# Sharing the copies of the transposed activations between the scalar and vector engines, with a later destination-column write and a faster attention add

A Trainium2 kernel in raw Bass, reviewed for correctness before it was run.

## The reference

~~~python
import numpy as np
import jax
import jax.numpy as jnp
def _softmax(x, axis=-1):
    return jax.nn.softmax(x, axis=axis)
def _gelu(x):
    return jax.nn.gelu(x, approximate=True)
def _silu(x):
    return jax.nn.silu(x)
def _sigmoid(x):
    return jax.nn.sigmoid(x)
def _layernorm(x, axis=-1, eps=1e-05):
    m = jnp.mean(x, axis=axis, keepdims=True)
    v = jnp.var(x, axis=axis, keepdims=True)
    return (x - m) / jnp.sqrt(v + eps)
def _scatter_add(tgt, idx, src, axis=0):
    return tgt.at[idx].add(src)
def _segment_sum(src, seg, n):
    return jax.ops.segment_sum(src, seg, n)
kernel_name = 'mk_prb_d1_jaxref_r8_32df17'
def setup_inputs(seed: int=0):
    np.random.seed(seed)
    _w = jnp.asarray
    def _L0_attn_setup():
        import jax, jax.numpy as jnp
        import numpy as np
        EMBED_DIM = 128
        NUM_HEADS = 8
        NUM_POINTS = 4
        B, N = (4, 1024)
        key = jax.random.key(seed)
        ks = jax.random.split(key, 8)
        C, H, P = (EMBED_DIM, NUM_HEADS, NUM_POINTS)
        sc = 1.0 / np.sqrt(C)
        x = jax.random.normal(ks[0], (B, N, C), dtype=jnp.float32)
        W_off = jax.random.normal(ks[1], (C, H * P * 2), dtype=jnp.float32) * sc
        b_off = jax.random.normal(ks[2], (H * P * 2,), dtype=jnp.float32) * 0.1
        W_attn = jax.random.normal(ks[3], (C, H * P), dtype=jnp.float32) * sc
        b_attn = jax.random.normal(ks[4], (H * P,), dtype=jnp.float32) * 0.1
        W_out = jax.random.normal(ks[5], (C, C), dtype=jnp.float32) * sc
        b_out = jax.random.normal(ks[6], (C,), dtype=jnp.float32) * 0.1
        return {'x': x, 'W_off': W_off, 'b_off': b_off, 'W_attn': W_attn, 'b_attn': b_attn, 'W_out': W_out, 'b_out': b_out}
    _L0_attn_in = _L0_attn_setup()
    def _L0_ffn_setup():
        import jax, jax.numpy as jnp
        import numpy as np
        B, S, DIM = (2, 256, 128)
        HID = 256
        E, NSH, TOPK = (8, 2, 2)
        def _ffn(x, w1, w2, w3):
            return jax.nn.silu(x @ w1.T) * (x @ w3.T) @ w2.T
        key = jax.random.key(seed)
        ks = jax.random.split(key, 8)
        sc = 0.02
        return {'x': jax.random.normal(ks[0], (B, S, DIM), jnp.float32), 'router_w': jax.random.normal(ks[1], (E, DIM), jnp.float32) * sc, 'expert_bias': jnp.zeros((E,), jnp.float32), 'w1': jax.random.normal(ks[2], (E, HID, DIM), jnp.float32) * sc, 'w3': jax.random.normal(ks[3], (E, HID, DIM), jnp.float32) * sc, 'w2': jax.random.normal(ks[4], (E, DIM, HID), jnp.float32) * sc, 'sw1': jax.random.normal(ks[5], (NSH, HID, DIM), jnp.float32) * sc, 'sw3': jax.random.normal(ks[6], (NSH, HID, DIM), jnp.float32) * sc, 'sw2': jax.random.normal(ks[7], (NSH, DIM, HID), jnp.float32) * sc}
    _L0_ffn_in = _L0_ffn_setup()
    _d = {'L0_attn_x': _L0_attn_in['x'], 'L0_attn_W_off': _L0_attn_in['W_off'], 'L0_attn_b_off': _L0_attn_in['b_off'], 'L0_attn_W_attn': _L0_attn_in['W_attn'], 'L0_attn_b_attn': _L0_attn_in['b_attn'], 'L0_attn_W_out': _L0_attn_in['W_out'], 'L0_attn_b_out': _L0_attn_in['b_out'], 'L0_ffn_router_w': _L0_ffn_in['router_w'], 'L0_ffn_expert_bias': _L0_ffn_in['expert_bias'], 'L0_ffn_w1': _L0_ffn_in['w1'], 'L0_ffn_w3': _L0_ffn_in['w3'], 'L0_ffn_w2': _L0_ffn_in['w2'], 'L0_ffn_sw1': _L0_ffn_in['sw1'], 'L0_ffn_sw3': _L0_ffn_in['sw3'], 'L0_ffn_sw2': _L0_ffn_in['sw2']}
    _x0 = _d['L0_attn_x']
    _d['L0_attn_x'] = jax.random.normal(jax.random.fold_in(jax.random.key(seed), 1), (8, 1024, 128), dtype=_x0.dtype)
    del _x0
    return _d
def reference(L0_attn_x, L0_attn_W_off, L0_attn_b_off, L0_attn_W_attn, L0_attn_b_attn, L0_attn_W_out, L0_attn_b_out, L0_ffn_router_w, L0_ffn_expert_bias, L0_ffn_w1, L0_ffn_w3, L0_ffn_w2, L0_ffn_sw1, L0_ffn_sw3, L0_ffn_sw2):
    def _L0_attn_ref(x, W_off, b_off, W_attn, b_attn, W_out, b_out):
        import jax, jax.numpy as jnp
        import numpy as np
        EMBED_DIM = 128
        NUM_HEADS = 8
        NUM_POINTS = 4
        B, N = (4, 1024)
        Bx, Nx, C = x.shape
        H, P = (NUM_HEADS, NUM_POINTS)
        off = (x @ W_off + b_off).reshape(Bx, Nx, H, P, 2)
        w = jax.nn.softmax((x @ W_attn + b_attn).reshape(Bx, Nx, H, P), axis=-1)
        idx = off[..., 0].astype(jnp.int32)
        idx = jnp.where(idx < 0, idx + C, idx)
        idx = jnp.clip(idx, 0, C - 1)
        x0 = x[:, 0, :]
        g = jnp.take_along_axis(x0, idx.reshape(Bx, -1), axis=1).reshape(Bx, Nx, H, P)
        s = jnp.sum(g * w, axis=(2, 3))
        out = jnp.broadcast_to(s[..., None], (Bx, Nx, C))
        return out @ W_out + b_out
    def _L0_ffn_ref(x, router_w, expert_bias, w1, w3, w2, sw1, sw3, sw2):
        import jax, jax.numpy as jnp
        import numpy as np
        B, S, DIM = (2, 256, 128)
        HID = 256
        E, NSH, TOPK = (8, 2, 2)
        def _ffn(x, w1, w2, w3):
            return jax.nn.silu(x @ w1.T) * (x @ w3.T) @ w2.T
        bs, sl, d = x.shape
        xf = x.reshape(-1, d)
        shared = jnp.zeros_like(xf)
        for i in range(sw1.shape[0]):
            shared = shared + _ffn(xf, sw1[i], sw2[i], sw3[i])
        logits = xf @ router_w.T + expert_bias
        rw, sel = jax.lax.top_k(logits, TOPK)
        rw = jax.nn.softmax(rw.astype(jnp.float32), axis=-1).astype(x.dtype)
        onehot = jax.nn.one_hot(sel, E, dtype=x.dtype)
        combine = jnp.einsum('tk,tke->te', rw, onehot)
        def body(acc, ew):
            e1, e3, e2, cw = ew
            acc = acc + cw[:, None] * _ffn(xf, e1, e2, e3)
            return (acc, None)
        out, _ = jax.lax.scan(body, jnp.zeros_like(xf), (w1, w3, w2, combine.T))
        out = out + shared
        return out.reshape(bs, sl, -1)
    x = L0_attn_x
    xn = _layernorm(x, axis=-1)
    x = x + _L0_attn_ref(xn, L0_attn_W_off, L0_attn_b_off, L0_attn_W_attn, L0_attn_b_attn, L0_attn_W_out, L0_attn_b_out) + _L0_ffn_ref(xn, L0_ffn_router_w, L0_ffn_expert_bias, L0_ffn_w1, L0_ffn_w3, L0_ffn_w2, L0_ffn_sw1, L0_ffn_sw3, L0_ffn_sw2)
    return x
_drawn_inputs = setup_inputs
def setup_inputs(seed=0):
    import zlib
    import numpy as np
    out = dict(_drawn_inputs(seed))
    spreads = {'L0_ffn_expert_bias': (0.0, 0.8)}
    factors = {'L0_attn_b_attn': 5.415,
     'L0_attn_b_out': 4.513,
     'L0_ffn_router_w': 8.0,
     'L0_ffn_w1': 8.0,
     'L0_ffn_w3': 8.0,
     'L0_ffn_w2': 8.0,
     'L0_ffn_sw1': 8.0,
     'L0_ffn_sw3': 8.0,
     'L0_ffn_sw2': 8.0}
    for name, (base, spread) in spreads.items():
        noise = np.random.default_rng([zlib.crc32(name.encode()), seed]).standard_normal(out[name].shape)
        drawn = base * np.exp(spread * noise) if base else spread * noise
        out[name] = jnp.asarray(drawn.astype(out[name].dtype))
    for name, factor in factors.items():
        out[name] = (out[name] * factor).astype(out[name].dtype)
    return out
~~~

## The kernel before

This version passed the check below.

Parts that the change does not touch are left out, as marked.

~~~python
from contextlib import ExitStack
import numpy as np
import concourse.bass as bass
from concourse import mybir
ALU = mybir.AluOpType
ACT = mybir.ActivationFunctionType
AX = mybir.AxisListType
F32 = mybir.dt.float32
F16 = mybir.dt.float16
I32 = mybir.dt.int32
I16 = mybir.dt.int16
U32 = mybir.dt.uint32
P = 128
BATCH, SEQ = 8, 1024
TOK = BATCH * SEQ
NT = TOK // P
BLK = 512
TPB = BLK // P
NB = TOK // BLK
TPS = SEQ // P
HEADS, POINTS = 8, 4
HP = HEADS * POINTS
E, NSH, HID = 8, 2, 256
NE = E + NSH
CHOICES = 2
PROJ = 2 * HP + E
NQ = 8
RING = 4
RUNS = [(0, 1, 8), (1, 7, 8), (1, 2, 7), (2, 6, 8), (2, 3, 6), (3, 5, 8), (3, 4, 5), (4, 5, 8), (5, 7, 8), (5, 6, 7), (6, 7, 8)]
PAIRS = [(u, v) for u, lo, hi in RUNS for v in range(lo, hi)]
NPAIR = len(PAIRS)
NEWS = [set(PAIRS[g]) - set(PAIRS[g - 1]) for g in range(1, NPAIR)]
assert len(set(PAIRS)) == NPAIR == E * (E - 1) // 2 and all(len(n) == 1 for n in NEWS)
COMER = [None] + [min(n) for n in NEWS]
EXTRAS = NPAIR - 1
TILES = NT
MAIN_STEPS = TILES // 2
XTILES = (EXTRAS + 1) // 2
STEPS = MAIN_STEPS + XTILES
SLOTS = TILES * P
ROWW = 137
CW, DEST = 128, 136
UNROLL = 8
FIELD = 3
PER_WORD = 5
HALF = 3
PER_LOAD = 5
WORDS = -(-TILES // PER_WORD)
XS = 4096.0
WS = 64.0
EPS = 1e-5
LO16, HI16 = 16, 8
GRP = 8
NG = HP // GRP
W1, W3, W2 = 0, HID, 2 * HID
WCOL = 3 * HID
UNITS = TOK // BLK * NSH * 2
ROUND = 8
PARTS = [(0, 2), (2, 5), (5, 10), (10, 16)]
PART_OF = [k for k, (lo, hi) in enumerate(PARTS) for _ in range(lo, hi)]
ROOT_AT = {1: 1, 2: 4, 3: 9}
FOURTH_FROM = 11
CSUM_BLOCK = 8
ATT = 4
APAIRS = NT // 2
GAP_UNIT, SEG_UNIT, TAB_UNIT, TABLE_UNIT, LOGIT_UNIT, SIZE_UNIT = 3, 6, 10, 12, 12, 14
SPREAD_UNIT = UNITS - 4
REG_LOAD = 4
PACE_FROM, PACE = 9, 50
ADDS = 2
AHEAD, OUT_SEMS = 8, 8
EXTRA_FROM = 8
class Job:
    def __init__(self, t=None, i=None):
        self.t, self.i = t, i
        self.main = t is not None
        self.step = t // 2 if self.main else MAIN_STEPS + i
        self.turns = not self.main or t % 2 == 0
        self.experts = 2 if self.main else min(2, EXTRAS - 2 * i)
        self.cols = self.experts * HID
JOBS = ([Job(t=t) for t in range(EXTRA_FROM)] + [Job(i=i) for i in range(XTILES)]
        + [Job(t=t) for t in range(EXTRA_FROM, TILES)])
NJOB = len(JOBS)
TURN_ORDER = [job.step for job in JOBS if job.turns]
for n, step in enumerate(TURN_ORDER):
    for job in JOBS:
        if job.step == step:
            job.turn = n
for q, job in enumerate(JOBS):
    job.place = q
FIRST_OF_TURN = [min(q for q in range(NJOB) if JOBS[q].turn == n) for n in range(STEPS)]
WRITE_AT = [min(n for n in range(AHEAD, STEPS) if FIRST_OF_TURN[n - AHEAD + 1] >= TPB * (i + 1) // ADDS + 3) for i in range(NB)]
LAST_EXTRA = max(job.place for job in JOBS if not job.main)
LAST_OF_TURN = [max(q for q in range(NJOB) if JOBS[q].turn == n) for n in range(STEPS)]
def comes_back(a):
    return max([g for g in range(a) if COMER[a] in PAIRS[g]], default=-1)
def constants():
    p = np.arange(P)
# ... lines 99 to 113 left out
    wide = lambda v: np.broadcast_to(v[None, :], (P, len(v)))
    return {
        "ident": np.eye(P, dtype=f16),
        "before": (p[:, None] < p[None, :]).astype(f16),
        "ones": np.ones((P, P), f16),
        "low_sel": (p[:, None] % LO16 == b_of[None, :]).astype(f16),
        "high_mask": (p[:, None] // LO16 == a_of[None, :]).astype(f16),
        "same_gather": (h_of[:, None] == g_of[None, :]).astype(f16),
        "from_last": wide(E - np.arange(E)).astype(f32),
        "tile_start": (P * p[:, None]).astype(f32),
        "pair_step": np.broadcast_to(pair_step[None], (P, 2 + 2 * E, NPAIR)).astype(f16),
        "away": away,
        "pack": pack,
        "dest": token.astype(np.int32),
        "ones32": np.ones((P, P), f32),
    }
def past(t, k):
    return not isinstance(t, int) or t >= k
def pipeline(eng, total, unroll, peel, parts, begin=lambda g: None):
    last = max(lag for lag, _ in parts)
    full = total // unroll
    for s in range(unroll * peel):
        if s % unroll == 0:
            begin(s // unroll)
        for lag, part in parts:
            if s >= lag:
                part((s - lag) // unroll, (s - lag) % unroll)
    if peel < full:
        with eng.Fori(peel, full) as g:
            begin(g)
            for r in range(unroll):
                for lag, part in parts:
# ... lines 146 to 162 left out
def layer_kernel(nc, x, wall, wproj, bproj, w_out, b_out, const, out, sorted_rows, y_rows):
    with ExitStack() as ctx:
        def sb(name, shape, dt):
            return ctx.enter_context(nc.sbuf_tensor(name, shape, dt))
        def sem(name):
            return ctx.enter_context(nc.semaphore(name))
        pAB = ctx.enter_context(nc.psum_tensor("pAB", [P, 4, 512], F32))
        pA, pB = pAB[:, 0:2, :], pAB[:, 2:4, :]
        pY = ctx.enter_context(nc.psum_tensor("pY", [P, 2, 512], F32))
        pV = ctx.enter_context(nc.psum_tensor("pV", [P, 2, 512], F32))
        base = sb("base", [P, NT, P], F32)
        rows = sb("rows", [P, NT, ROWW], I32)
        xT = sb("xT", [P, NB, 2, BLK], F16)
# ... lines 176 to 237 left out
        attn_all = sb("attn_all", [P, NT], F32)
        xr = rows[:].rearrange("p (r k) w -> p r k w", k=2)
        xrT = hotT[:].rearrange("p i c -> p (i c)").rearrange("p (r k s c) -> p r k s c", r=RING, k=2, s=2)
        xe = proj[:].bitcast(I32).rearrange("p t c -> p (t c)")[:, 0:EXTRAS * ROWW].rearrange("p (a w) -> p a w", w=ROWW)
        yt = xT[:].bitcast(F32).rearrange("p i s (t c) -> p (i s t) c", c=P)
        spread = hot_row[:, 0:TILES * 2 * E].rearrange("p (t m) -> p t m", m=2 * E)
        sides = early[:, 512:1536].rearrange("p (t k e) -> p t k e", k=2, e=E)
# ... lines 245 to 249 left out
        tsel = small[:].rearrange("p r c -> p (r c)").bitcast(F16).rearrange("p (g c) -> p g c", g=BATCH * 2)
        rows16 = rows[:].bitcast(F16)
        rows32 = rows[:].bitcast(F32)
        xr16 = xr.bitcast(F16)
        xr32 = xr.bitcast(F32)
# ... lines 255 to 260 left out
        first_in = sem("first_in")
        const_in = sem("const_in")
        w_split_hi = sem("w_split_hi")
        w_split = sem("w_split")
        w2_ready = sem("w2_ready")
        wp_hi = sem("wp_hi")
        share_set = sem("share_set")
        small_split = sem("small_split")
        pool_go = sem("pool_go")
        stats_done = sem("stats_done")
        dv = sem("dv")
        var_ready = sem("var_ready")
        root_ready = sem("root_ready")
        scaled = sem("scaled")
        xs_ready = sem("xs_ready")
        xs_fourth = sem("xs_fourth")
        rows_hi = sem("rows_hi")
        rows_lo = sem("rows_lo")
        turned = sem("turned")
        xt_ready = sem("xt_ready")
        proj_done = sem("proj_done")
        proj_read = sem("proj_read")
        meta_init = sem("meta_init")
        scratch_free = sem("scratch_free")
        gap_ready = sem("gap_ready")
        choice_ready = sem("choice_ready")
        gap_exp = sem("gap_exp")
        cw_pair = sem("cw_pair")
        cw_part = sem("cw_part")
        cw_ready = sem("cw_ready")
        seg_ready = sem("seg_ready")
# ... lines 292 to 355 left out
        def _(sp):
            for q in range(NQ):
                sp.dma_start(base_blk[:, NB // NQ * q:NB // NQ * (q + 1), :],
                             x_blk[NB // NQ * q:NB // NQ * (q + 1)].rearrange("i p w -> p i w")).then_inc(x_in[q], 16)
                if q == NQ // 2 - 1:
                    for r in range(2):
                        sp.dma_start(wraw[:, r, 0:W2], wall[r, :, 0:W2]).then_inc(w_in[r], 16)
            for dst, src in [(wo[:], w_out), (bo_raw[:], b_out.broadcast_to([P, P]))] + [(c[k][:], const[k]) for k in const if k != "ident"]:
                sp.dma_start(dst, src).then_inc(const_in, 16)
            for r in range(2):
                sp.dma_start(second[:, :, r, :], wall[r, :, W2:WCOL].rearrange("p (h c) -> p h c", h=2)).then_inc(w2_ready, 16)
# ... lines 367 to 382 left out
            sp.wait_ge(sorted_in, 16 * NT)
            for n, step in enumerate(TURN_ORDER):
                if n >= AHEAD:
                    sp.wait_ge(d_turn, n + 1 - AHEAD)
                if step < MAIN_STEPS:
                    sp.dma_start(xr[:, step], sorted_steps[step]).then_inc(d_in[n % AHEAD], 16)
                else:
                    if step == MAIN_STEPS:
                        sp.wait_ge(hot_ready, BATCH)
                        sp.wait_ge(aw_ready, 2 * BATCH)
                        sp.wait_ge(extras_ready, 1)
                    for a in range(2 * (step - MAIN_STEPS) + 1, min(2 * (step - MAIN_STEPS) + 2, EXTRAS) + 1):
                        load_extra(a, d_in[n % AHEAD])
                for i in range(NB):
                    if n == WRITE_AT[i]:
                        write_block(i)
            sp.wait_ge(out_done, 16 * NB)
        @block.tensor
        def _(pe):
            def turn(g, r):
                i = 4 * g + r
                pe.wait_ge(rows_lo, i + 1)
                if past(i, 2):
                    pe.wait_ge(xt_ready, i - 1)
                for bank, off in ((pA, 0), (pB, P)):
                    for j in range(TPB):
                        mm = pe.matmul(bank[:, r % 2, j * P:(j + 1) * P],
                                       rows16[:, bass.ds(TPB * i + j, 1), off:off + P].rearrange("p o c -> p (o c)"),
                                       c["ident"][:], start=True, stop=True)
                mm.then_inc(turned, 1)
            def project(g, r):
                i = 4 * g + r
                pe.wait_ge(xt_ready, i + 1)
                if past(i, 2):
                    pe.wait_ge(proj_read, i - 1)
                for j in range(TPB):
                    for m, (s, w) in enumerate(((0, 0), (0, 1), (1, 0), (1, 1))):
                        mm = pe.matmul(pV[:, r % 2, j * PROJ:(j + 1) * PROJ],
                                       xT[:, bass.ds(i, 1), s, j * P:(j + 1) * P].rearrange("p o c -> p (o c)"),
                                       wp[:, w, :], start=(m == 0), stop=(m == 3))
                mm.then_inc(proj_done, 1)
                if i == CSUM_BLOCK:
                    pe.wait_ge(const_in, 16 * n_const)
                    pe.matmul(pY[:, 1, 0:P], c["ones32"][:], wo[:], start=True, stop=True).then_inc(csum_done, 1)
            pe.wait_ge(small_split, 1)
            pipeline(pe, NB, 4, 4, [(0, turn), (1, project)])
            def routing_products(g, u):
                n = ROUND * g + u
# ... lines 431 to 451 left out
            def first_products(b, u):
                n, x, h = 8 * b + u, (u // 2) % 2, u % 2
                if past(n, 2):
                    pe.wait_ge(hf_done, n - 1)
                xi = lambda s: xT[:, bass.ds(2 * b + u // 4, 1), s, :].rearrange("p o c -> p (o c)")
                for bank, col in ((pA, W1), (pB, W3)):
                    w = slice(col + h * P, col + (h + 1) * P)
                    pe.matmul(bank[:, u % 2, :], whi[:, x, w], xi(0), start=True, stop=False)
# ... lines 460 to 512 left out
            FIRST, SECOND = 2, 4
            FIRST_LEAD = SECOND - FIRST + 1
# ... lines 515 to 546 left out
            def spread_sides():
                pe.wait_ge(spread_ready, 1)
                pe.wait_ge(y_read, NB)
                for b in range(2):
                    mm = pe.matmul(pY[:, b, :], c["ones"][:], spread.rearrange("p t m -> p (t m)")[:, b * BLK:(b + 1) * BLK],
# ... lines 552 to 592 left out
            def r_second(g, r):
# ... lines 594 to 599 left out
                if q >= 2:
                    pe.wait_ge(d_y, q - 1)
                else:
                    pe.wait_ge(y_read, NB)
                for k in range(job.experts):
                    o = pY[:, q % 2, k * P:(k + 1) * P]
                    for h in range(2):
                        c0 = (2 * k + h) * P
                        if job.main:
                            w = second_weight(job.t, k, h)
                        else:
                            w = second[:, h, NSH + COMER[2 * job.i + k + 1], :]
                        mm = pe.matmul(o, hbuf[:, q % 4, c0:c0 + P], w, start=(h == 0), stop=(h == 1))
# ... lines 613 to 617 left out
            load_experts(0)
            pipeline(pe, NJOB, UNROLL, NJOB // UNROLL, [(0, r_turn), (SECOND, r_second), (FIRST, r_first)])
        @block.scalar
        def _(act):
# ... lines 622 to 624 left out
                act.wait_ge(w_in[r], 16 * (g + 1))
                nc.scalar.activation(whi[:, bass.ds(2 * g + r, 1), 0:W2].rearrange("p o c -> p (o c)"),
                                     wraw[:, r, 0:W2], ACT.Copy, scale=WS).then_inc(w_split_hi, 1)
            def root(k):
                part = slice(TPB * PARTS[k][0], TPB * PARTS[k][1])
                act.wait_ge(var_ready, k + 1)
                nc.scalar.activation(st[:, 5, part], st[:, 4, part], ACT.Sqrt).then_inc(root_ready, 1)
            root(0)
            act.wait_ge(first_in, 16 * 3)
            nc.scalar.activation(wp[:, 0, :], wp_raw[:], ACT.Copy, scale=WS).then_inc(wp_hi, 1)
            def normalise(g, r):
                i = 4 * g + r
                act.wait_ge(scaled, PART_OF[i] + 1)
                if i >= 4:
                    act.wait_ge(rows_lo, i - 3)
                for j in range(TPB - 1 if i >= FOURTH_FROM else TPB):
                    t = TPB * i + j
                    a = nc.scalar.activation(xs[:, r, j, :], base[:, t, :], ACT.Identity, bias=st[:, 1, t:t + 1],
                                             scale=st[:, 7, t:t + 1])
                a.then_inc(xs_ready, 1)
            def turned_copy(g, r):
                i = 4 * g + r
                act.wait_ge(turned, i + 1)
                for s, bank in enumerate((pA, pB)):
                    a = nc.scalar.copy(xT[:, bass.ds(i, 1), s, :].rearrange("p o c -> p (o c)"), bank[:, r % 2, :])
                a.then_inc(xt_ready, 1)
            def later_roots(g, r):
                for k, step in ROOT_AT.items():
                    if 4 * g + r == step:
                        root(k)
            def shared_high(g, r):
                i = 4 * g + r
                if i == CSUM_BLOCK:
                    act.wait_ge(const_in, 16 * n_const)
                    nc.scalar.copy(bo[:], bo_raw[:]).then_inc(wp_hi, 1)
                if i >= NB - NSH:
                    split_high(0, i - (NB - NSH))
            pipeline(act, NB, 4, 4, [(0, normalise), (1, shared_high), (2, turned_copy), (0, later_roots)])
            def exponentials(g, u):
                n = ROUND * g + u
# ... lines 665 to 681 left out
            def silu_unit(b, u):
                n = 8 * b + u
                act.wait_ge(l1, n + 1)
                if past(n, 2):
                    act.wait_ge(hf_done, n - 1)
                nc.scalar.activation(silu[:, u % 2, :], pA[:, u % 2, :], ACT.Silu,
                                     scale=1 / (XS * WS)).then_inc(silu_done, 1)
            def hot_copy(g, u):
# ... lines 690 to 706 left out
            def r_xt(g, r):
                job = JOBS[UNROLL * g + r]
                if not job.turns:
                    return
                act.wait_ge(d_turn, job.turn + 1)
                if job.turn == 0:
                    act.wait_ge(v_done, APAIRS)
                if job.turn >= RING:
                    act.wait_ge(d_l1, LAST_OF_TURN[job.turn - RING] + 1)
                n = 2 if job.main else job.experts
                nc.scalar.copy(xrT[:, job.turn % RING, 0:n], pT16[:, job.turn % 2, 0:n]).then_inc(d_xt, 1)
                if job.turn == 0:
                    act.wait_ge(sides_done, 1)
                    nc.scalar.copy(sides.rearrange("p t k e -> p (t k e)"), pY[:].rearrange("p b c -> p (b c)")).then_inc(sides_ready, 1)
            def r_silu(g, r):
                q = UNROLL * g + r
                job = JOBS[q]
                act.wait_ge(d_a, q + 1)
                if q >= 2:
                    act.wait_ge(d_hf, q - 1)
                else:
                    act.wait_ge(hf_done, UNITS)
                    act.wait_ge(l2, UNITS)
                nc.scalar.activation(silu[:, q % 2, 0:job.cols], pAB[:, 2 * (q % 2), 0:job.cols], ACT.Silu,
                                     scale=1 / (XS * WS)).then_inc(d_silu, 1)
            pipeline(act, NJOB, UNROLL, NJOB // UNROLL, [(0, r_xt), (2, r_silu)])
        @block.gpsimd
        def _(pool):
            nc.gpsimd.memset(share[:], 2.0 / P).then_inc(share_set, 1)
            pool.wait_ge(const_in, 16 * n_const)
            nc.gpsimd.tensor_copy(rows[:, :, DEST], c["dest"][:]).then_inc(meta_init, 1)
            def rows_low(g, r):
                i = 4 * g + r
                pool.wait_ge(rows_hi, i + 1)
                pool.sem_inc(pool_go, 1)
                nc.gpsimd.tensor_tensor(rows16[:, bass.ds(TPB * i, TPB), P:2 * P], xs[:, r, :, :],
                                        rows16[:, bass.ds(TPB * i, TPB), 0:P], ALU.subtract).then_inc(rows_lo, 1)
            pipeline(pool, NB, 4, 1, [(0, rows_low)])
            pool.wait_ge(cw_pair, 1)
            for m, (choice, k) in enumerate(((5, 8), (4, 9))):
                nc.gpsimd.tensor_tensor(r8[:, choice], r8[:, choice], rt[:, k, :].unsqueeze(2).broadcast_to([P, NT, E]),
                                        ALU.mult).then_inc(cw_part, 1)
            pool.wait_ge(cw_part, 2)
            nc.gpsimd.tensor_tensor(rows32[:, :, CW:CW + E], r8[:, 5], r8[:, 4], ALU.add).then_inc(cw_ready, 1)
            pool.wait_ge(slot_ready, 1)
            pool.wait_ge(cw_ready, 1)
            pool.wait_ge(meta_init, 1)
            for t in range(NT):
                pool.wait_ge(hf_done, min(PACE_FROM + t * PACE // NT, UNITS))
                pool.indirect_dma_start(sorted_rows, bass.IndirectOffsetOnAxis(ap=slot[:, t:t + 1].bitcast(U32), axis=0),
                                        rows[:, t, :], None, bounds_check=SLOTS - 1).then_inc(sorted_in, 16)
            for i in range(NB):
                pool.wait_ge(l1, 4 * i + 4)
                nc.gpsimd.memset(yt[:, TPB * i:TPB * (i + 1)], 0.0).then_inc(y_cleared, 1)
            def r_send(job):
                t = job.t
                pool.wait_ge(d_y, max(job.place, LAST_EXTRA) + 1)
                if t >= OUT_SEMS:
                    pool.wait_ge(d_out[t % OUT_SEMS], 16 * (t // OUT_SEMS))
                pool.sem_inc(pool_go, 1)
                pool.indirect_dma_start(out_rows, bass.IndirectOffsetOnAxis(ap=xr[:, job.step, t % 2, DEST:DEST + 1].bitcast(U32), axis=0),
                                        yt[:, t], None, bounds_check=TOK - 1, oob_is_err=False,
                                        compute_op=ALU.add).then_inc(d_out[t % OUT_SEMS], 16)
            pool.wait_ge(out_done, 16 * NB)
            for job in JOBS:
                if job.main:
                    r_send(job)
            for t in range(TILES - OUT_SEMS, TILES):
                pool.wait_ge(d_out[t % OUT_SEMS], 16 * (t // OUT_SEMS + 1))
        @block.vector
        def _(dve):
# ... lines 778 to 787 left out
            def block_statistics(i):
                if i % (NB // NQ) == 0:
                    dve.wait_ge(x_in[i // (NB // NQ)], 16)
                for t in range(TPB * i, TPB * (i + 1)):
                    ins = v.bn_stats(stats[:, t, :], base[:, t, :])
                ins.then_inc(stats_done, 1)
            def variances(k):
# ... lines 795 to 798 left out
                v.tensor_tensor(st[:, 2, part], of(2), of(5), ALU.add)
                then(v.tensor_tensor(st[:, 1, part], of(1), of(4), ALU.subtract))
                then(v.scalar_tensor_tensor(st[:, 3, part], st[:, 1, part], P / 4.0, st[:, 1, part], ALU.mult, ALU.mult))
                then(v.tensor_tensor(st[:, 2, part], st[:, 2, part], st[:, 3, part], ALU.add))
                v.tensor_scalar(st[:, 4, part], st[:, 2, part], 1.0 / P / (2 * XS) ** 2, EPS / (2 * XS) ** 2,
                                ALU.mult, ALU.add).then_inc(var_ready, 1)
            def scales(part):
                row = lambda k: st[:, k, TPB * PARTS[part][0]:TPB * PARTS[part][1]]
                dve.wait_ge(root_ready, part + 1)
                then(v.reciprocal(row(6), row(5)))
                then(v.tensor_tensor(row(6), row(6), row(4), ALU.mult))
                then(v.tensor_tensor(row(6), row(6), row(5), ALU.add))
                then(v.reciprocal(row(7), row(6)))
                v.scalar_tensor_tensor(row(1), row(0), -0.5, row(7), ALU.mult, ALU.mult).then_inc(scaled, 1)
            for i in range(*PARTS[0]):
                block_statistics(i)
# ... lines 815 to 821 left out
            variances(1)
            def later_parts(g, r):
                i = 4 * g + r
                if i == 1:
                    scales(1)
                if i == 5:
                    scales(2)
                if i == 10:
                    scales(3)
                for later in {1: (5,), 2: (6, 7), 3: (8, 9), 5: (10,), 6: (11,), 7: (12, 13), 8: (14,), 9: (15,)}.get(i, ()):
                    block_statistics(later)
                if i == 4:
                    variances(2)
                if i == 9:
                    variances(3)
                if i == CSUM_BLOCK + 3:
                    dve.wait_ge(csum_done, 1)
                    v.tensor_scalar(csum[:], pY[:, 1, 0:P], 1 / XS, None, ALU.mult)
                    dve.wait_ge(wp_hi, 2)
                    v.tensor_tensor(bo[P // 2:P, :], bo_raw[P // 2:P, :], bo[P // 2:P, :], ALU.subtract).then_inc(small_split, 1)
            def normalise_fourth(g, r):
                i = 4 * g + r
                if i < FOURTH_FROM:
                    return
                dve.wait_ge(scaled, PART_OF[i] + 1)
                dve.wait_ge(rows_lo, i - 3)
                t = TPB * i + TPB - 1
                v.tensor_scalar(xs[:, r, TPB - 1, :], base[:, t, :], st[:, 7, t:t + 1], st[:, 1, t:t + 1],
                                ALU.mult, ALU.add).then_inc(xs_fourth, 1)
            def rows_high(g, r):
                i = 4 * g + r
                dve.wait_ge(xs_ready, i + 1)
                if i >= FOURTH_FROM:
                    dve.wait_ge(xs_fourth, i + 1 - FOURTH_FROM)
                v.tensor_copy(rows16[:, TPB * i:TPB * (i + 1), 0:P], xs[:, r, :, :]).then_inc(rows_hi, 1)
            def read_projections(g, r):
                i = 4 * g + r
                dve.wait_ge(proj_done, i + 1)
                v.scalar_tensor_tensor(proj[:, bass.ds(TPB * i, TPB), :],
                                       pV[:, r % 2, 0:TPB * PROJ].rearrange("p (j c) -> p j c", c=PROJ), 1 / (XS * WS),
                                       bp[:].unsqueeze(1).broadcast_to([P, TPB, PROJ]),
                                       ALU.mult, ALU.add).then_inc(proj_read, 1)
            def shared_low(g, r):
                i = 4 * g + r
                if i >= NB - NSH:
                    split_low(0, i - (NB - NSH))
            pipeline(dve, NB, 4, 4, [(0, later_parts), (0, normalise_fourth), (0, rows_high), (4, read_projections), (2, shared_low)])
            def hf_unit(b, u):
                n = 8 * b + u
                dve.wait_ge(silu_done, n + 1)
                if past(n, 4):
                    dve.wait_ge(l2, n - 3)
                v.scalar_tensor_tensor(hbuf[:, u % 4, :], pB[:, u % 2, :], 1 / (XS * WS), silu[:, u % 2, :],
                                       ALU.mult, ALU.mult).then_inc(hf_done, 1)
            def add_shared(b, u):
                if u % 4 != 3:
                    return
                i = 2 * b + u // 4
                dve.wait_ge(l2, 4 * i + 4)
                row = base_blk[:, bass.ds(i, 1), :].rearrange("p o w -> p (o w)")
                v.scalar_tensor_tensor(row, pY[:, u // 4, :], 1.0, row, ALU.mult, ALU.add).then_inc(y_read, 1)
            shared_parts = [(0, hf_unit, 0, UNITS), (4, add_shared, 0, UNITS)]
            unit = [0]
            def shared_unit():
                straight(unit[0], unit[0] + 1, shared_parts)
                unit[0] += 1
            dve.wait_ge(proj_read, NB)
            logits = proj[:, :, 2 * HP:PROJ]
            wide8 = lambda a: a.unsqueeze(2).broadcast_to([P, NT, E])
            from_last = c["from_last"][:].unsqueeze(1).broadcast_to([P, NT, E])
            def largest(values, eq, score, out_max, out_rank):
                then(v.tensor_reduce(out_max, values, AX.X, ALU.max))
                then(v.tensor_tensor(eq, values, wide8(out_max), ALU.is_equal))
                then(v.tensor_tensor(score, eq, from_last, ALU.mult))
                then(v.tensor_reduce(out_rank, score, AX.X, ALU.max))
            largest(logits, r8[:, 0], r8[:, 1], rt[:, 0, :], rt[:, 1, :])
            shared_unit()
            then(v.tensor_tensor(r8[:, 5], r8[:, 1], wide8(rt[:, 1, :]), ALU.is_equal))
            then(v.scalar_tensor_tensor(r8[:, 3], r8[:, 5], -1e30, logits, ALU.mult, ALU.add))
            shared_unit()
            largest(r8[:, 3], r8[:, 0], r8[:, 1], rt[:, 2, :], rt[:, 3, :])
# ... lines 903 to 906 left out
            dve.wait_ge(choice_ready, 1)
            then(v.tensor_tensor(member, by_expert(r8[:, 5]), by_expert(r8[:, 4]), ALU.add))
            shared_unit()
            first_pair = 0
# ... lines 911 to 917 left out
            v.memset(seg16[:, 0, 0:1], 0.0)
            then(v.tensor_tensor_scan(scan.rearrange("p g t -> p (g t)"), flat, flat, 0.0, ALU.add, ALU.max))
            then(v.tensor_copy(seg16[:, 0, 1:NPAIR], scan[:, 0:NPAIR - 1, NT - 1]))
            v.tensor_tensor(seg16[:, 1, :], scan[:, :, NT - 1], seg16[:, 0, :], ALU.subtract).then_inc(seg_ready, 1)
            shared_unit()
            dve.wait_ge(gap_exp, 1)
            then(v.tensor_scalar(rt[:, 6, :], rt[:, 5, :], 1.0, None, ALU.add))
            then(v.reciprocal(rt[:, 8, :], rt[:, 6, :]))
            v.tensor_tensor(rt[:, 9, :], rt[:, 8, :], rt[:, 5, :], ALU.mult).then_inc(cw_pair, 1)
            shared_unit()
            assert unit[0] >= SEG_UNIT
            dve.wait_ge(seg_done, 1)
            then(v.scalar_tensor_tensor(seg[:, 0, :], pV[:, 0, 0:NPAIR], -1.0, seg16[:, 0, :], ALU.add, ALU.subtract))
            then(v.tensor_tensor(place, scan, seg[:, 0, :].unsqueeze(2).broadcast_to([P, NPAIR, NT]), ALU.add))
            shared_unit()
            then(v.tensor_tensor(place, place, paired, ALU.mult))
            then(v.tensor_reduce(rt[:, 0, :], place.rearrange("p g t -> p t g"), AX.X, ALU.add))
            v.tensor_copy(slot[:], rt[:, 0, :]).then_inc(slot_ready, 1)
            shared_unit()
            then(v.scalar_tensor_tensor(tab_scr, pV[:, 0, 32:32 + NPAIR].unsqueeze(1).broadcast_to([P, 2 + 2 * E, NPAIR]),
                                        c["tile_start"][:], c["pair_step"][:], ALU.is_le, ALU.mult))
            then(v.tensor_reduce(tab_f[:], tab_scr, AX.X, ALU.add))
            v.tensor_copy(tab16[:], tab_f[:, 0:2]).then_inc(tab_ready, 1)
            first_row = xT[:, 0:NB:2, :, 0].unsqueeze(3).broadcast_to([P, BATCH, 2, HI16 * GRP])
            mask = c["high_mask"][:].unsqueeze(1).unsqueeze(1).broadcast_to([P, BATCH, 2, HI16 * GRP])
            dve.wait_ge(xt_ready, NB)
            then(v.tensor_tensor(tsel.rearrange("p (b s) c -> p b s c", s=2), mask, first_row, ALU.mult))
            shared_unit()
            weight4 = weight.rearrange("p t (h k) -> p t h k", k=POINTS)
            wide4 = lambda a: a.unsqueeze(3).broadcast_to([P, NT, HEADS, POINTS])
            then(v.tensor_reduce(wmax[:, 0], weight4, AX.X, ALU.max))
            shared_unit()
            assert unit[0] >= TAB_UNIT
            dve.wait_ge(tab_done, 1)
            part = lambda k, h: pV[0:1, 0, (k + 2) * P + h * WORDS:(k + 2) * P + (h + 1) * WORDS]
            for h in range(2):
                v.tensor_scalar(words[:, h, :], part(1, h), float(2 ** FIELD), None, ALU.mult)
                then(v.tensor_copy(words[:, 2 + h, :], part(0, h)))
            for h in range(2):
                then(v.tensor_tensor(words[:, h, :], words[:, h, :], words[:, 2 + h, :], ALU.bitwise_or))
            then(v.tensor_scalar(words[:, 1, :], words[:, 1, :], 2 * HALF * FIELD, None, ALU.logical_shift_left))
# ... lines 959 to 963 left out
            idx3 = idx.rearrange("p (t k) -> p t k", k=HP)
            v.tensor_scalar(offsets, offsets, 127.5, -128.0, ALU.min, ALU.max).then_inc(clipped, 1)
            shared_unit()
            assert unit[0] >= TABLE_UNIT
# ... lines 968 to 975 left out
            dve.wait_ge(logit_exp, 1)
            then(v.tensor_reduce(wmax[:, 1], weight4, AX.X, ALU.add))
            shared_unit()
            then(v.reciprocal(wmax[:, 0], wmax[:, 1]))
# ... lines 980 to 1106 left out
            def side_sums(g, r):
                job = JOBS[UNROLL * g + r]
                if job.main and job.turns:
                    dve.wait_ge(side_parts, job.step + 1)
                    v.tensor_reduce(share_w[:, 2 * job.step:2 * job.step + 2], side_scr[:, job.step % 2], AX.X, ALU.add).then_inc(share_ready, 1)
            def extra_shares(g, r):
                job = JOBS[UNROLL * g + r]
# ... lines 1114 to 1120 left out
            def y_first(g, r):
# ... lines 1122 to 1124 left out
                if q == 0:
                    dve.wait_ge(y_cleared, NB)
                if job.main:
                    dve.wait_ge(share_ready, job.step + 1)
                    if q == LAST_EXTRA + 1:
                        dve.wait_ge(d_y, q)
                    v.scalar_tensor_tensor(yt[:, job.t], pY[:, q % 2, 0:P], share_w[:, job.t, 0:1], yt[:, job.t],
                                           ALU.mult, ALU.add).then_inc(y_half, 1)
                else:
                    a = 2 * job.i + 1
# ... lines 1135 to 1137 left out
                    v.scalar_tensor_tensor(row, pY[:, q % 2, 0:P], extra_w[:, a:a + 1], row, ALU.mult, ALU.add
                                           ).then_inc(y_half if job.experts == 2 else d_y, 1)
            def y_second(g, r):
                job = JOBS[UNROLL * g + r]
                q = job.place
                if job.experts < 2:
                    return
                dve.wait_ge(y_half, q + 1 if q <= LAST_EXTRA else q)
                if job.main:
                    v.scalar_tensor_tensor(yt[:, job.t], pY[:, q % 2, P:2 * P], share_w[:, job.t, 1:2], yt[:, job.t],
                                           ALU.mult, ALU.add).then_inc(d_y, 1)
                else:
                    a = 2 * job.i + 2
# ... lines 1151 to 1156 left out
            def r_attention(g, r):
                q = UNROLL * g + r
                for tile in range(ADDS * q, min(ADDS * (q + 1), NT)):
                    ins = add_attention(tile)
                    if tile % TPB == TPB - 1:
                        ins.then_inc(attn_added, 1)
            dve.wait_ge(y_read, NB)
            dve.wait_ge(attn_saved, BATCH)
            pipeline(dve, NJOB, UNROLL, NJOB // UNROLL, [(5, y_first), (0, r_attention), (0, load_tiles), (2, side_products), (5, y_second), (2, r_hf),
                                                         (3, side_sums), (2, extra_shares)])
def kernel(**inputs):
# ... lines 1168 to 1185 left out
    dram = {k: nc.dram_tensor("in_" + k, v.shape, mybir.dt.from_np(v.dtype), kind="ExternalInput").ap()
            for k, v in arrays.items()}
    out = nc.dram_tensor("out_dram", a["x"].shape, F32, kind="ExternalOutput").ap()
    sorted_rows = nc.dram_tensor("sorted_rows", [SLOTS, ROWW], I32, kind="Internal").ap()
    y_rows = nc.dram_tensor("y_rows", [CHOICES * TOK, P], F32, kind="Internal").ap()
# ... lines 1191 to 1196 left out
~~~

## The change

The front phase is limited by the scalar engine, so from block 6 on the vector engine evacuates the low half of each transposed block (`pB`) while the scalar engine evacuates only the high half (`pA`). This replaces the earlier scheme, in which the vector engine normalised a fourth of each late block. `turned_copies` converts a block count into the number of copies that `xt_ready` must have counted. The Pool's destination-column copy moves behind its low-part work, and the attention add handles three tiles per job instead of two.

~~~diff
--- before.py
+++ after.py
@@ -58,17 +58,17 @@
 ROUND = 8
 PARTS = [(0, 2), (2, 5), (5, 10), (10, 16)]
 PART_OF = [k for k, (lo, hi) in enumerate(PARTS) for _ in range(lo, hi)]
 ROOT_AT = {1: 1, 2: 4, 3: 9}
-FOURTH_FROM = 11
+COPY_FROM = 6
 CSUM_BLOCK = 8
 ATT = 4
 APAIRS = NT // 2
 GAP_UNIT, SEG_UNIT, TAB_UNIT, TABLE_UNIT, LOGIT_UNIT, SIZE_UNIT = 3, 6, 10, 12, 12, 14
 SPREAD_UNIT = UNITS - 4
 REG_LOAD = 4
 PACE_FROM, PACE = 9, 50
-ADDS = 2
+ADDS = 3
 AHEAD, OUT_SEMS = 8, 8
 EXTRA_FROM = 8
 class Job:
     def __init__(self, t=None, i=None):
@@ -126,8 +126,10 @@
         "pack": pack,
         "dest": token.astype(np.int32),
         "ones32": np.ones((P, P), f32),
     }
+def turned_copies(n):
+    return n + max(0, n - COPY_FROM)
 def past(t, k):
     return not isinstance(t, int) or t >= k
 def pipeline(eng, total, unroll, peel, parts, begin=lambda g: None):
     last = max(lag for lag, _ in parts)
@@ -272,9 +274,8 @@
         var_ready = sem("var_ready")
         root_ready = sem("root_ready")
         scaled = sem("scaled")
         xs_ready = sem("xs_ready")
-        xs_fourth = sem("xs_fourth")
         rows_hi = sem("rows_hi")
         rows_lo = sem("rows_lo")
         turned = sem("turned")
         xt_ready = sem("xt_ready")
@@ -402,18 +403,18 @@
             def turn(g, r):
                 i = 4 * g + r
                 pe.wait_ge(rows_lo, i + 1)
                 if past(i, 2):
-                    pe.wait_ge(xt_ready, i - 1)
+                    pe.wait_ge(xt_ready, turned_copies(i - 1))
                 for bank, off in ((pA, 0), (pB, P)):
                     for j in range(TPB):
                         mm = pe.matmul(bank[:, r % 2, j * P:(j + 1) * P],
                                        rows16[:, bass.ds(TPB * i + j, 1), off:off + P].rearrange("p o c -> p (o c)"),
                                        c["ident"][:], start=True, stop=True)
                 mm.then_inc(turned, 1)
             def project(g, r):
                 i = 4 * g + r
-                pe.wait_ge(xt_ready, i + 1)
+                pe.wait_ge(xt_ready, turned_copies(i + 1))
                 if past(i, 2):
                     pe.wait_ge(proj_read, i - 1)
                 for j in range(TPB):
                     for m, (s, w) in enumerate(((0, 0), (0, 1), (1, 0), (1, 1))):
@@ -636,17 +637,17 @@
                 i = 4 * g + r
                 act.wait_ge(scaled, PART_OF[i] + 1)
                 if i >= 4:
                     act.wait_ge(rows_lo, i - 3)
-                for j in range(TPB - 1 if i >= FOURTH_FROM else TPB):
+                for j in range(TPB):
                     t = TPB * i + j
                     a = nc.scalar.activation(xs[:, r, j, :], base[:, t, :], ACT.Identity, bias=st[:, 1, t:t + 1],
                                              scale=st[:, 7, t:t + 1])
                 a.then_inc(xs_ready, 1)
             def turned_copy(g, r):
                 i = 4 * g + r
                 act.wait_ge(turned, i + 1)
-                for s, bank in enumerate((pA, pB)):
+                for s, bank in enumerate((pA, pB) if i < COPY_FROM else (pA,)):
                     a = nc.scalar.copy(xT[:, bass.ds(i, 1), s, :].rearrange("p o c -> p (o c)"), bank[:, r % 2, :])
                 a.then_inc(xt_ready, 1)
             def later_roots(g, r):
                 for k, step in ROOT_AT.items():
@@ -732,17 +733,17 @@
             pipeline(act, NJOB, UNROLL, NJOB // UNROLL, [(0, r_xt), (2, r_silu)])
         @block.gpsimd
         def _(pool):
             nc.gpsimd.memset(share[:], 2.0 / P).then_inc(share_set, 1)
-            pool.wait_ge(const_in, 16 * n_const)
-            nc.gpsimd.tensor_copy(rows[:, :, DEST], c["dest"][:]).then_inc(meta_init, 1)
             def rows_low(g, r):
                 i = 4 * g + r
                 pool.wait_ge(rows_hi, i + 1)
                 pool.sem_inc(pool_go, 1)
                 nc.gpsimd.tensor_tensor(rows16[:, bass.ds(TPB * i, TPB), P:2 * P], xs[:, r, :, :],
                                         rows16[:, bass.ds(TPB * i, TPB), 0:P], ALU.subtract).then_inc(rows_lo, 1)
             pipeline(pool, NB, 4, 1, [(0, rows_low)])
+            pool.wait_ge(const_in, 16 * n_const)
+            nc.gpsimd.tensor_copy(rows[:, :, DEST], c["dest"][:]).then_inc(meta_init, 1)
             pool.wait_ge(cw_pair, 1)
             for m, (choice, k) in enumerate(((5, 8), (4, 9))):
                 nc.gpsimd.tensor_tensor(r8[:, choice], r8[:, choice], rt[:, k, :].unsqueeze(2).broadcast_to([P, NT, E]),
                                         ALU.mult).then_inc(cw_part, 1)
@@ -838,22 +839,16 @@
                     dve.wait_ge(csum_done, 1)
                     v.tensor_scalar(csum[:], pY[:, 1, 0:P], 1 / XS, None, ALU.mult)
                     dve.wait_ge(wp_hi, 2)
                     v.tensor_tensor(bo[P // 2:P, :], bo_raw[P // 2:P, :], bo[P // 2:P, :], ALU.subtract).then_inc(small_split, 1)
-            def normalise_fourth(g, r):
+            def turned_low(g, r):
                 i = 4 * g + r
-                if i < FOURTH_FROM:
-                    return
-                dve.wait_ge(scaled, PART_OF[i] + 1)
-                dve.wait_ge(rows_lo, i - 3)
-                t = TPB * i + TPB - 1
-                v.tensor_scalar(xs[:, r, TPB - 1, :], base[:, t, :], st[:, 7, t:t + 1], st[:, 1, t:t + 1],
-                                ALU.mult, ALU.add).then_inc(xs_fourth, 1)
+                if i >= COPY_FROM:
+                    dve.wait_ge(turned, i + 1)
+                    v.tensor_copy(xT[:, i, 1, :], pB[:, r % 2, :]).then_inc(xt_ready, 1)
             def rows_high(g, r):
                 i = 4 * g + r
                 dve.wait_ge(xs_ready, i + 1)
-                if i >= FOURTH_FROM:
-                    dve.wait_ge(xs_fourth, i + 1 - FOURTH_FROM)
                 v.tensor_copy(rows16[:, TPB * i:TPB * (i + 1), 0:P], xs[:, r, :, :]).then_inc(rows_hi, 1)
             def read_projections(g, r):
                 i = 4 * g + r
                 dve.wait_ge(proj_done, i + 1)
@@ -864,9 +859,9 @@
             def shared_low(g, r):
                 i = 4 * g + r
                 if i >= NB - NSH:
                     split_low(0, i - (NB - NSH))
-            pipeline(dve, NB, 4, 4, [(0, later_parts), (0, normalise_fourth), (0, rows_high), (4, read_projections), (2, shared_low)])
+            pipeline(dve, NB, 4, 4, [(0, later_parts), (0, rows_high), (2, turned_low), (4, read_projections), (2, shared_low)])
             def hf_unit(b, u):
                 n = 8 * b + u
                 dve.wait_ge(silu_done, n + 1)
                 if past(n, 4):
@@ -939,9 +934,9 @@
             then(v.tensor_reduce(tab_f[:], tab_scr, AX.X, ALU.add))
             v.tensor_copy(tab16[:], tab_f[:, 0:2]).then_inc(tab_ready, 1)
             first_row = xT[:, 0:NB:2, :, 0].unsqueeze(3).broadcast_to([P, BATCH, 2, HI16 * GRP])
             mask = c["high_mask"][:].unsqueeze(1).unsqueeze(1).broadcast_to([P, BATCH, 2, HI16 * GRP])
-            dve.wait_ge(xt_ready, NB)
+            dve.wait_ge(xt_ready, turned_copies(NB))
             then(v.tensor_tensor(tsel.rearrange("p (b s) c -> p b s c", s=2), mask, first_row, ALU.mult))
             shared_unit()
             weight4 = weight.rearrange("p t (h k) -> p t h k", k=POINTS)
             wide4 = lambda a: a.unsqueeze(3).broadcast_to([P, NT, HEADS, POINTS])
~~~

## The check

The check is the build for the chip, then a run in the instruction-level simulator with its race detector on. The run must end, and the outputs must be finite and agree with the reference within bounds. The ways it can end:

A. it passes
B. a data race: two accesses to the same memory (SBUF, PSUM or DRAM) that nothing orders, a PSUM bank conflict among them
C. a semaphore race: a wait that different increments can meet, or an increment or clear that is not ordered with a wait and can change what the wait sees
D. deadlock or hang: instructions wait on each other for ever, whether the build finds the cycle, the simulator stops, or the run times out
E. NaN or inf turns up in an output or on the way
F. wrong values: finite, but they differ from the reference by more than the check allows
G. a read of memory that was never written or still holds another tile's data, or an access out of bounds
H. the build refuses the kernel: no space, an operand or instruction that the hardware rules do not allow, or a check of the builder such as low-precision accumulation
I. the chip stops the program with an error

## The review, before the run

**`xt_ready`, the riskiest place.** It used to have one producer. Now ACT increments it once per block, and DVE's `turned_low` increments it again for each block from 6 on. PE waits on intermediate values: `pe.wait_ge(xt_ready, turned_copies(i + 1))` in `project` and `turned_copies(i - 1)` in `turn`.

A total count is enough only if the increments reaching it are fixed. Values up to 6 are fixed. DVE's first increment, for block 6, follows `rows_high(8)`. That needs `normalise(8)`, which ACT issues after `turned_copy(5)`.

Value 8 is not fixed. `project(6)` waits for `turned_copies(7) = 8`, meant as seven ACT copies (blocks 0..6) plus DVE's block 6. Eight ACT copies (blocks 0..7) also make 8. The chain to that second set is:
- PE issues `turn(7)` before `project(6)`, because the parts are `[(0, turn), (1, project)]`.
- `turn(7)` needs `rows_lo >= 8` and `xt_ready >= turned_copies(6) = 6`. Neither involves `turned_low`.
- `rows_lo` 8 needs `rows_high(7)`, at DVE step 7. `turned_low(6)` sits in step 8, after `rows_high(8)`.
- ACT runs `turned_copy(7)` in step 9, after `normalise(9)`. That needs `rows_lo >= 6`, `scaled >= 3` and `turned >= 8`, and again nothing from `turned_low(6)`.

So ACT can raise the semaphore to 8 while DVE has not copied block 6. `project(6)` would then read `xT[:, 6, 1]` unwritten. `turn(8)`, which also waits for 8, could overwrite `pB[:, 0]` before DVE reads it.

The pattern repeats. `project(8)` waits for 12, which ten ACT copies plus two DVE copies also meet. In the usual timing DVE probably gets there first, so the values may come out right, but no instruction orders it. The old code kept DVE's contribution apart in `xs_fourth`; a separate semaphore for the DVE copies would close this.

**Final waits on `xt_ready`.** `turned_copies(16) = 26` equals 16 ACT plus 10 DVE increments. `project(15)` and the DVE wait before `first_row` therefore cover every copy. Later PE readers of `xT` follow `project(15)` in program order.

**PSUM banks.** ACT reads `pA` and DVE reads `pB`, in different banks. The PSUM page of the Trainium skill makes the hazard one of bank and quadrant, so these two reads do not collide. The PSUM doubt found here is the `pB` reuse above.

**Deadlock.** `turn(i)` needs `turned_low(i-2)`, at DVE step i. Earlier in that step stands `rows_high(i)`, which needs `normalise(i)` and so `rows_lo >= i - 3`. All of these precede `turn(i)`. At step 11 DVE waits for `csum_done`, which needs `project(8)` and so `turned_low(8)` at step 10. There is no cycle.

**`xs` ring.** All four tiles are ACT's again. ACT waits `rows_lo >= i - 3`, which orders reuse after Pool's read; Pool's read itself follows DVE's read through `rows_hi`. Removing `xs_fourth` leaves no wait behind in the changed code.

**`meta_init`.** Column 136 is disjoint from the fp16 words 0..127 and the weights at 128..135. The scatter still waits for `meta_init`, and `const_in` does not depend on Pool.

**`ADDS = 3`.** Tile 4i+3 is added at job (4i+3)//3. `WRITE_AT` requires `FIRST_OF_TURN[n - 7] >= 4(i+1)//3 + 3`, which is later. Three consecutive tiles contain at most one block end, so `attn_added` still counts 16. The last group is clipped by `min(..., NT)`.

**Numerics and build.** `tensor_copy` from fp32 PSUM to fp16 SBUF performs the same conversion ACT did. With `peel` 4 of 4 the loop is fully unrolled, so `i` is an int in `xT[:, i, 1, :]` and in `turned_copies`.

**Least trust:** the intermediate PE waits on the two-producer `xt_ready`. A detector may instead report the resulting `xT` or `pB` conflict, or accept the order actually seen.

A 0.15, B 0.11, C 0.67, D 0.02, E 0.01, F 0.01, G 0.01, H 0.01, I 0.01

Forecast: C

## The result

The version failed with a semaphore race.

~~~text
SemaphoreRace: PE (I-623) waits for semaphore $128 xt_ready >= 8, which can be met by Activation (I-13584) (incremented it to 7), DVE (I-15251) (incremented it to 8) and also by Activation (I-13584) (incremented it to 7), Activation (I-13594) (incremented it to 9): on hardware the wait may pass after either.
~~~

## The repair

A later version passed the same check. Against the failing version:

~~~diff
--- before.py
+++ after.py
@@ -121,20 +121,18 @@
         "same_gather": (h_of[:, None] == g_of[None, :]).astype(f16),
         "from_last": wide(E - np.arange(E)).astype(f32),
         "tile_start": (P * p[:, None]).astype(f32),
         "pair_step": np.broadcast_to(pair_step[None], (P, 2 + 2 * E, NPAIR)).astype(f16),
         "away": away,
         "pack": pack,
         "dest": token.astype(np.int32),
         "ones32": np.ones((P, P), f32),
     }
-def turned_copies(n):
-    return n + max(0, n - COPY_FROM)
 def past(t, k):
     return not isinstance(t, int) or t >= k
 def pipeline(eng, total, unroll, peel, parts, begin=lambda g: None):
     last = max(lag for lag, _ in parts)
     full = total // unroll
     for s in range(unroll * peel):
         if s % unroll == 0:
             begin(s // unroll)
         for lag, part in parts:
@@ -273,18 +271,19 @@
         dv = sem("dv")
         var_ready = sem("var_ready")
         root_ready = sem("root_ready")
         scaled = sem("scaled")
         xs_ready = sem("xs_ready")
         rows_hi = sem("rows_hi")
         rows_lo = sem("rows_lo")
         turned = sem("turned")
         xt_ready = sem("xt_ready")
+        xt_low = sem("xt_low")
         proj_done = sem("proj_done")
         proj_read = sem("proj_read")
         meta_init = sem("meta_init")
         scratch_free = sem("scratch_free")
         gap_ready = sem("gap_ready")
         choice_ready = sem("choice_ready")
         gap_exp = sem("gap_exp")
         cw_pair = sem("cw_pair")
         cw_part = sem("cw_part")
@@ -398,28 +397,32 @@
                     if n == WRITE_AT[i]:
                         write_block(i)
             sp.wait_ge(out_done, 16 * NB)
         @block.tensor
         def _(pe):
             def turn(g, r):
                 i = 4 * g + r
                 pe.wait_ge(rows_lo, i + 1)
                 if past(i, 2):
-                    pe.wait_ge(xt_ready, turned_copies(i - 1))
+                    pe.wait_ge(xt_ready, i - 1)
+                if i - 2 >= COPY_FROM:
+                    pe.wait_ge(xt_low, i - 1 - COPY_FROM)
                 for bank, off in ((pA, 0), (pB, P)):
                     for j in range(TPB):
                         mm = pe.matmul(bank[:, r % 2, j * P:(j + 1) * P],
                                        rows16[:, bass.ds(TPB * i + j, 1), off:off + P].rearrange("p o c -> p (o c)"),
                                        c["ident"][:], start=True, stop=True)
                 mm.then_inc(turned, 1)
             def project(g, r):
                 i = 4 * g + r
-                pe.wait_ge(xt_ready, turned_copies(i + 1))
+                pe.wait_ge(xt_ready, i + 1)
+                if i >= COPY_FROM:
+                    pe.wait_ge(xt_low, i + 1 - COPY_FROM)
                 if past(i, 2):
                     pe.wait_ge(proj_read, i - 1)
                 for j in range(TPB):
                     for m, (s, w) in enumerate(((0, 0), (0, 1), (1, 0), (1, 1))):
                         mm = pe.matmul(pV[:, r % 2, j * PROJ:(j + 1) * PROJ],
                                        xT[:, bass.ds(i, 1), s, j * P:(j + 1) * P].rearrange("p o c -> p (o c)"),
                                        wp[:, w, :], start=(m == 0), stop=(m == 3))
                 mm.then_inc(proj_done, 1)
                 if i == CSUM_BLOCK:
@@ -838,19 +841,19 @@
                 if i == CSUM_BLOCK + 3:
                     dve.wait_ge(csum_done, 1)
                     v.tensor_scalar(csum[:], pY[:, 1, 0:P], 1 / XS, None, ALU.mult)
                     dve.wait_ge(wp_hi, 2)
                     v.tensor_tensor(bo[P // 2:P, :], bo_raw[P // 2:P, :], bo[P // 2:P, :], ALU.subtract).then_inc(small_split, 1)
             def turned_low(g, r):
                 i = 4 * g + r
                 if i >= COPY_FROM:
                     dve.wait_ge(turned, i + 1)
-                    v.tensor_copy(xT[:, i, 1, :], pB[:, r % 2, :]).then_inc(xt_ready, 1)
+                    v.tensor_copy(xT[:, i, 1, :], pB[:, r % 2, :]).then_inc(xt_low, 1)
             def rows_high(g, r):
                 i = 4 * g + r
                 dve.wait_ge(xs_ready, i + 1)
                 v.tensor_copy(rows16[:, TPB * i:TPB * (i + 1), 0:P], xs[:, r, :, :]).then_inc(rows_hi, 1)
             def read_projections(g, r):
                 i = 4 * g + r
                 dve.wait_ge(proj_done, i + 1)
                 v.scalar_tensor_tensor(proj[:, bass.ds(TPB * i, TPB), :],
                                        pV[:, r % 2, 0:TPB * PROJ].rearrange("p (j c) -> p j c", c=PROJ), 1 / (XS * WS),
@@ -929,19 +932,20 @@
             then(v.tensor_reduce(rt[:, 0, :], place.rearrange("p g t -> p t g"), AX.X, ALU.add))
             v.tensor_copy(slot[:], rt[:, 0, :]).then_inc(slot_ready, 1)
             shared_unit()
             then(v.scalar_tensor_tensor(tab_scr, pV[:, 0, 32:32 + NPAIR].unsqueeze(1).broadcast_to([P, 2 + 2 * E, NPAIR]),
                                         c["tile_start"][:], c["pair_step"][:], ALU.is_le, ALU.mult))
             then(v.tensor_reduce(tab_f[:], tab_scr, AX.X, ALU.add))
             v.tensor_copy(tab16[:], tab_f[:, 0:2]).then_inc(tab_ready, 1)
             first_row = xT[:, 0:NB:2, :, 0].unsqueeze(3).broadcast_to([P, BATCH, 2, HI16 * GRP])
             mask = c["high_mask"][:].unsqueeze(1).unsqueeze(1).broadcast_to([P, BATCH, 2, HI16 * GRP])
-            dve.wait_ge(xt_ready, turned_copies(NB))
+            dve.wait_ge(xt_ready, NB)
+            dve.wait_ge(xt_low, NB - COPY_FROM)
             then(v.tensor_tensor(tsel.rearrange("p (b s) c -> p b s c", s=2), mask, first_row, ALU.mult))
             shared_unit()
             weight4 = weight.rearrange("p t (h k) -> p t h k", k=POINTS)
             wide4 = lambda a: a.unsqueeze(3).broadcast_to([P, NT, HEADS, POINTS])
             then(v.tensor_reduce(wmax[:, 0], weight4, AX.X, ALU.max))
             shared_unit()
             assert unit[0] >= TAB_UNIT
             dve.wait_ge(tab_done, 1)
             part = lambda k, h: pV[0:1, 0, (k + 2) * P + h * WORDS:(k + 2) * P + (h + 1) * WORDS]
~~~

## Which parts matter

Each of these was run through the same check:

- only the part of the repair at lines 282 to 282 (from `proj_done = sem("proj_done")`) of the failing version: failed with a semaphore race, as before
- the repair without its part at lines 130 to 131 (from `def turned_copies(n):`) of the failing version: passed the check
- the repair without its part at lines 847 to 847 (from `v.tensor_copy(xT[:, i, 1, :], pB[:, r % 2, :]).then_inc(xt_ready, 1)`) of the failing version: deadlocked ("DeadlockException: Deadlock detected! / simulate(): machine quiescent with 18 timeline(s) still parked — deadlock: /   core 0 I-13622: parked on SemWait { wait: SyncWait { sync_type: semaphore, id: 127, ant_name: Some("turned"), wait_mode: sem_ge_imm, wait_value: Some(9), wait_reg: None }, receive_overhead_ns: 8 }")

## Why

**The fault.** From block `COPY_FROM = 6` on, two engines raise `xt_ready`. ACT does so through `a.then_inc(xt_ready, 1)` in `turned_copy`. DVE does so through `v.tensor_copy(xT[:, i, 1, :], pB[:, r % 2, :]).then_inc(xt_ready, 1)`. PE waits for intermediate sums of the two, through `turned_copies`.

The message names `xt_ready >= 8`. `turned_copies(7)` is 7 + 1 = 8, and two PE waits ask for it: `project(6)` through `turned_copies(i + 1)`, and later `turn(8)` through `turned_copies(i - 1)`. The message does not say which of them is I-623; `project(6)` is first in code order.

The intended meaning of 8 is seven ACT copies, blocks 0 to 6, plus DVE's copy of block 6. Eight ACT copies, blocks 0 to 7, give the same number. The second set is reachable:
- DVE issues `turned_low(6)` in pipeline step 8, behind `later_parts(8)` and `rows_high(8)`.
- PE issues `turn(7)` ahead of `project(6)`. It needs `rows_lo >= 8`, which follows `rows_high(7)` in DVE step 7, and `xt_ready >= 6`, which six ACT copies supply.
- ACT issues `turned_copy(7)` in its step 9. It needs `turned >= 8` and, ahead of it, the waits of `normalise(9)` and `shared_high(8)`. None of these depends on `turned_low(6)`.

In the simulated run the order was ACT to 7, DVE to 8, ACT to 9. The tool's alternative drops the DVE increment and takes the next ACT one, which would then be the eighth. Nothing orders that ACT increment after DVE's, so the wait does not prove that block 6's low half was copied. Another wait happens to cover that copy: `project(6)` also waits for `proj_read >= 5`, which `read_projections(4)` raises in DVE step 8, behind `turned_low(6)` in DVE's order.

**The repair.** `turned_low` now increments a new semaphore, `xt_low`, and ACT alone increments `xt_ready`. Each semaphore then counts one engine's copies in that engine's order.

`project(6)` asks for `xt_ready >= 7` and `xt_low >= 1`. `turn(8)` asks for the same two values, so `pB[:, 0]` is free before it is written again. The last DVE wait asks for 16 and for 10. Neither wait can now be met by the other engine's copies, so each proves the copies it stands for without leaning on `proj_read`.

**What the partial runs show.**
- Declaring `xt_low` alone changes nothing: the same class of race was reported.
- Leaving `turned_copies` defined but unused passed, so deleting it is tidying.
- Leaving out the line that moves the increment to `xt_low` deadlocked. In PE order `turn(7)` comes first, then `project(6)`, which waits for `xt_low >= 1`; nothing raises it. `turn(8)` stands behind that wait and never lifts `turned` to 9. The quoted timeline, parked on `turned` with `wait_value: Some(9)`, waits for that `turn(8)`.

The waits in `turn`, `project` and before `first_row` were not run one by one. The old final value 26 was unambiguous as a total of 16 and 10. It had to change because `xt_ready` now ends at 16 (not run).

The repair leaves `ADDS = 3`, the later `meta_init` copy, and the removal of `xs_fourth` as they were, and it passed; they have nothing to do with the fault.

**Not settled.** The result prints one finding. Whether it would also have reported `xT` or `pB` as a data race is not shown.

## On a chip

If ACT's eighth copy overtakes DVE's first, the `xt_ready` wait passes early, but `project(6)` still waits for `proj_read >= 5`, whose increment stands behind `turned_low(6)` on DVE, and `turn(8)` stands behind `project(6)`. So the mix in the message need not give wrong data. The opposite mix near the end may: `project(13)` asks for 22, which 13 ACT copies and 9 DVE copies also make, and nothing printed keeps `turned_low(14)` behind `turned_copy(13)`, so `xT[:, 13, 0]` could be read before ACT writes it. The lines that end the pipeline are not printed, and this was not run. The ambiguity of the wait rests on the code and the tool's words "on hardware the wait may pass after either". In the simulated order DVE came first, and no run on a chip is shown, so how often it would strike is unknown.

## The review in hindsight

The review was right in letter and place. The deciding step was to ask which sets of increments can make one number: "Eight ACT copies (blocks 0..7) also make 8." It then showed the second set reachable by placing `turn(7)` ahead of `project(6)`, and `turned_low(6)` behind `rows_high(8)`. The message names the same semaphore, the same value and the same two producers.

Its guess that "In the usual timing DVE probably gets there first" agrees with the printed order 7, 8, 9. The separate semaphore it proposed is what the repair adds.

One small gap: the walk through ACT step 9 lists the waits of `normalise(9)` and `turned_copy(7)` but skips `shared_high(8)`, which stands between them and waits for `const_in`. That wait does not come from DVE, so the second set is still reachable. A larger gap is in the stated harm: the review says that `project(6)` would read `xT[:, 6, 1]` unwritten and that `turn(8)` could overwrite `pB[:, 0]`, but it does not weigh the wait `pe.wait_ge(proj_read, i - 1)` in `project`, which orders both behind `turned_low(6)`. The semaphore race stands all the same.

## What to carry to other kernels

When a change gives a semaphore a second producer engine, take every intermediate wait value and list each mix of increments that can reach it; the sum proves the intended increments only if every other mix is ruled out. A wait for the grand total of both producers stays unambiguous, but the values on the way to it may not. Giving each producer its own semaphore cured it here, and the increment has to move together with the new waits: the run that kept the old increment deadlocked.
